# A change to a kernel

A Trainium2 kernel in raw Bass. Each change is traced through the code before it is run; then its result is given, and at the end why.

## The inputs

The reference program's inputs, by name, type and shape:

~~~text
x: float32 [1024, 512]
src: int32 [17408]
dst: int32 [17408]
L0_gnn_W: float32 [512, 512]
L0_gnn_b: float32 [512]
L0_gnn_diffusion_weights: float32 [4]
L0_ffn_Wg: float32 [512, 64]
L0_ffn_bg: float32 [64]
L0_ffn_W1: float32 [64, 512, 256]
L0_ffn_b1: float32 [64, 256]
L0_ffn_W2: float32 [64, 256, 512]
L0_ffn_b2: float32 [64, 512]
L0_ffn_gamma: float32 [512]
L0_ffn_beta: float32 [512]
L1_gnn_W1: float32 [512, 1024]
L1_gnn_att_src1: float32 [8, 128]
L1_gnn_att_dst1: float32 [8, 128]
L1_gnn_b1: float32 [1024]
L1_gnn_W2: float32 [1024, 512]
L1_gnn_att_src2: float32 [8, 64]
L1_gnn_att_dst2: float32 [8, 64]
L1_gnn_b2: float32 [512]
L1_ffn_Wr: float32 [512, 8]
L1_ffn_br: float32 [8]
L1_ffn_W1: float32 [8, 512, 256]
L1_ffn_b1: float32 [8, 256]
L1_ffn_W2: float32 [8, 256, 512]
L1_ffn_b2: float32 [8, 512]
~~~

## The kernel

This version passes the check below. Parts that the changes do not touch are left out, as marked.

~~~python
from contextlib import ExitStack
import concourse.bass as bass
from concourse import mybir
ALU = mybir.AluOpType
ACT = mybir.ActivationFunctionType
F32 = mybir.dt.float32
F32R = mybir.dt.float32r
BF16 = mybir.dt.bfloat16
F16 = mybir.dt.float16
I32 = mybir.dt.int32
U32 = mybir.dt.uint32
X = mybir.AxisListType.X
RMAX = bass.bass_isa.ReduceOp.max
P = 128
KIB = 1024
NEG = -1.0e30
LN_EPS = 1e-5
NEG_SLOPE = 0.2
def build(nc, ins, out):
    x_d, src_d, dst_d = ins["x"], ins["src"], ins["dst"]
    N, D = x_d.shape
    E = src_d.shape[0]
    NT = N // P
    KD = D // P
# ... lines 25 to 29 left out
    HEADS, CH1 = ins["L1_gnn_att_src1"].shape
    CH2 = ins["L1_gnn_att_src2"].shape[1]
    F1 = HEADS * CH1
    KF = F1 // P
    EC = 4
    EP = EC * P
    EQ = E // EP
    assert E % EP == 0 and EQ <= P and N == 8 * P
    ctx = ExitStack()
    with ctx:
        used = []
        def sem(name):
            used.append(nc.alloc_semaphore(name))
            return used[-1]
# ... lines 44 to 49 left out
        def place(name, shape, dt, at):
            return nc.alloc_sbuf_tensor_at(name, shape, dt, offset=BASE + at)
# ... lines 52 to 54 left out
        PS = ctx.enter_context(nc.psum_tensor("PS", [P, 8, 512], F32))
# ... lines 56 to 58 left out
        CT = place("CT", [P, NT, N], F32, 48 * KIB)
        mask = place("mask", [P, NT, N], BF16, 80 * KIB)
        iota = place("iota", [P, N], F16, 96 * KIB)
        ident = place("ident", [P, P], F32, 98 * KIB)
        onesb = place("onesb", [P, P], BF16, 98 * KIB + 512)
        before = place("before", [P, P], BF16, 98 * KIB + 768)
        zerob = place("zerob", [P, 512], BF16, 99 * KIB)
# ... lines 66 to 83 left out
        def bcast(v, n):
            return v.rearrange("(o n) -> o n", o=1).to_broadcast([P, n])
# ... lines 86 to 99 left out
                    def link(ins):
                        n[0] += 1
                        ins.then_inc(s_chain, 1)
                        dve.wait_ge(s_chain, n[0])
# ... lines 104 to 122 left out
                def _(act):
                    act.wait_ge(s_stat, 1)
                    act.activation(sq[:], ve[:], ACT.Sqrt).then_inc(s_sqrt, 1)
                    for t in range(NT):
                        act.wait_ge(s_turned, t + 1)
                        act.copy(xT[:, :, t * P:(t + 1) * P],
                                 PS[:, t % 2, :].rearrange("p (k n) -> p k n", k=KD)).then_inc(s_moved, 1)
# ... lines 130 to 157 left out
        rows = place("rows", [1, 6, NT], F32, 206 * KIB + 256)
# ... lines 159 to 167 left out
        with nc.Block() as block:
            @block.sync
            def _(sp):
                sp.dma_start(dstq[:], dst_d.rearrange("(q e) -> q e", e=EP)).then_inc(s_in_e, 16)
                sp.dma_start(srcq[:], src_d.rearrange("(q e) -> q e", e=EP)).then_inc(s_in_e, 16)
                sp.dma_start(x[:], x_d.rearrange("(t p) d -> p t d", p=P)).then_inc(s_in_x, 16)
                sp.dma_start(W0[:], ins["L0_gnn_W"].rearrange("(k p) n -> p k n", p=P)).then_inc(s_in_w, 16)
                sp.dma_start(b0[:], bcast(ins["L0_gnn_b"], D)).then_inc(s_in_w, 16)
                sp.dma_start(wdiff[:], bcast(ins["L0_gnn_diffusion_weights"], STEPS + 1)).then_inc(s_in_w, 16)
# ... lines 177 to 179 left out
                def link(ins):
                    n[0] += 1
                    ins.then_inc(s_chp, 1)
                    pool.wait_ge(s_chp, n[0])
# ... lines 184 to 204 left out
            def _(dve):
                n = [0]
                def link(ins):
                    n[0] += 1
                    ins.then_inc(s_chain, 1)
                    dve.wait_ge(s_chain, n[0])
# ... lines 211 to 240 left out
                for t in range(NT):
                    first = dve.value_load(rowi[0:1, 0, t:t + 1], min_val=0, max_val=NT * EQ)
# ... lines 243 to 285 left out
            def _(pe):
# ... lines 287 to 296 left out
                for t in range(NT):
                    first = pe.value_load(rowi[0:1, 0, t:t + 1], min_val=0, max_val=NT * EQ)
# ... lines 299 to 331 left out
        s_sum, s_cur, s_hi, s_lo, s_acc = (sem("gnn_" + k) for k in ("sum", "cur", "hi", "lo", "acc"))
        s_chain = sem("gnn_chain")
        s_one, s_ln, s_none, s_log = (sem("gnn_" + k) for k in ("one", "ln", "none", "log"))
# ... lines 335 to 387 left out
                def link(ins):
                    n_link[0] += 1
                    ins.then_inc(s_chain, 1)
                    dve.wait_ge(s_chain, n_link[0])
# ... lines 392 to 421 left out
        def routing(name, X0, K, logits_w, bias_d, b2_d, flat, NB, xs, xln, xT, sb, prefetch):
            s_w, s_log, s_logm, s_exp, s_pick = (sem(f"{name}_{k}") for k in ("w", "logits", "moved", "exp", "pick"))
# ... lines 424 to 430 left out
            first, more, off, offo, nbi = sb["first"], sb["more"], sb["off"], sb["offo"], sb["nbi"]
# ... lines 432 to 437 left out
            with nc.Block() as block:
# ... lines 439 to 489 left out
                def _(dve):
                    n = [0]
                    def link(ins):
                        n[0] += 1
                        ins.then_inc(s_chain, 1)
                        dve.wait_ge(s_chain, n[0])
# ... lines 496 to 518 left out
                    last = dve.tensor_tensor(M[:].rearrange("p t k e -> p (t k) e"),
# ... lines 520 to 555 left out
                    if K > 1:
# ... lines 557 to 562 left out
                        for t in range(NT):
                            last = dve.scalar_tensor_tensor(sw[:, t, :], M[:, t, 1, :], top[:, t, 1:2], sw[:, t, :],
# ... lines 565 to 571 left out
                    rows = cnt if flat else more
# ... lines 573 to 596 left out
        def router_buffers(tag, X0, K, NB, flat, at, scratch=None):
# ... lines 598 to 610 left out
            for group in (names, passing):
                if group is passing:
                    made["end"] = at
                    at = at if scratch is None else scratch
# ... lines 615 to 650 left out
        def wait(eng, s, v):
            if not isinstance(v, int) or v > 0:
                eng.wait_ge(s, v)
# ... lines 654 to 666 left out
        def attention_vectors(pool):
# ... lines 668 to 672 left out
            def fetch(i):
                W_d, _, _, _, k, c = parts[i]
# ... lines 675 to 704 left out
        def experts(tag, blocks, table, W1_d, W2_d, b1_d, xs, ys, rows, loop, s_w, fetched, owner=None,
# ... lines 706 to 721 left out
            s_t, s_tm, s_h, s_hm, s_y, s_ym = (sem(tag + "_" + k) for k in ("t", "tm", "h", "hm", "y", "ym"))
            s_hh, s_hl, s_wh, s_wl = (sem(f"{tag}_{k}") for k in ("hh", "hl", "wh", "wl"))
            s_b1, s_b1t, s_b1m = (sem(tag + "_" + k) for k in ("b1", "b1t", "b1m"))
# ... lines 725 to 728 left out
            with nc.Block() as block:
                @block.gpsimd
                def _(pool):
                    pool.memset(xg[HALF:P, :, :], 0.0).then_inc(s_clear, 1)
                    pool.wait_ge(s_clear, 1)
                    if beside is not None:
                        beside(pool)
                @block.sync
                def _(sp):
                    sp.dma_start(b1s[0:NX, :], b1_d).then_inc(s_b1, 16)
                    def body(e, g, j, last):
                        wait(sp, s_y, e - 3)
                        row = first_row(sp, table, e, rows)
                        load_rows(sp, e, row, j)
                        if not fetched or not isinstance(e, int) or e >= 4:
                            load_weights(sp, W1_d, W2_d, expert(sp, e), j, s_w)
                    sp.wait_ge(s_clear, 1)
                    loop(sp, body)
                @block.tensor
                def _(pe):
# ... lines 749 to 778 left out
                    def body(e, g, j, last):
                        if not last:
                            turn(e + 1, g + 1 if j == 3 else g, (j + 1) % 4)
                        hidden(e, g, j)
                        if not (isinstance(e, int) and e == 0):
                            output(e - 1, (j + 3) % 4)
# ... lines 785 to 787 left out
                def _(act):
# ... lines 789 to 791 left out
                    def body(e, g, j, last):
# ... lines 793 to 795 left out
                        for c in range(HC):
                            a = act.activation(hT[:, j % 2, c, :], PS[:, 2 + j % 2, c * P:(c + 1) * P], ACT.Relu,
                                               bias=b1T[:, c, col])
# ... lines 799 to 805 left out
                    def upper(e, g, j):
                        act.wait_ge(s_w[j], (g + 1) * 32)
                        wait(act, s_y, e - 1)
                        act.copy(w2h[:, j % 2, :, :], w2r[:, j, :, :]).then_inc(s_wh, 1)
                    def store(e, j):
# ... lines 811 to 813 left out
                        wait(act, s_ys, 16 * (e + 1))
                        act.dma_start(ys[bass.ds(row, P), :], yo[:, j, :]).then_inc(s_ys, 16)
# ... lines 816 to 821 left out
                def _(dve):
                    def turned(e, j):
                        dve.wait_ge(s_t, e + 1)
                        wait(dve, s_h, e - 1)
                        dve.tensor_copy(xgT[:, j % 2, :, :].rearrange("p k n -> p (k n)"), PS[:, j % 2, :]
                                        ).then_inc(s_tm, 1)
                    def moved(e, g, j):
                        dve.wait_ge(s_y, e + 1)
                        wait(dve, s_ys, 16 * (e - 2))
                        dve.tensor_copy(yo[:, j, :], PS[:, 4 + j % 2, :]).then_inc(s_ym, 1)
# ... lines 832 to 837 left out
                    def body(e, g, j, last):
# ... lines 839 to 855 left out
        s_next, s_w, s_xg, s_ys = (sem("x1_" + k) for k in ("next", "w", "xg", "ys"))
        s_t, s_tm, s_h, s_hm, s_y, s_ym = (sem("x1_" + k) for k in ("t", "tm", "h", "hm", "y", "ym"))
        with nc.Block() as block:
            def each(eng, body):
                more = eng.value_load(owni[0:1, NO0:NO0 + 1], min_val=0, max_val=NO0)
                with eng.If(more > 0):
                    with eng.Fori(0, more) as j:
                        eng.wait_ge(s_next, j + 1)
                        body(j)
            @block.sync
            def _(sp):
                def body(j):
                    e = sp.value_load(owni[0:1, bass.ds(j, 1)], min_val=0, max_val=NX0 - 1)
                    row = first_row(sp, starti, j, N * TOPK)
                    sp.dma_start(xg[:, 0, :], xs_dram[0][bass.ds(row, P), :]).then_inc(s_xg, 16)
# ... lines 871 to 875 left out
                    sp.dma_start(ys_dram[0][bass.ds(row, P), :], yo[:, 0, :]).then_inc(s_ys, 16)
# ... lines 877 to 881 left out
            def _(pe):
                def body(j):
# ... lines 884 to 889 left out
                    for c in range(HC):
                        for k in range(KD):
                            mm = pe.matmul(PS[:, 2, c * P:(c + 1) * P], w1r[:, 0, k, c * P:(c + 1) * P],
                                           xgT[:, 0, k, :], start=(k == 0), stop=(k == KD - 1))
                    mm.then_inc(s_h, 1)
                    pe.wait_ge(s_hm, j + 1)
# ... lines 896 to 899 left out
                each(pe, body)
            @block.scalar
            def _(act):
                def body(j):
                    e = act.value_load(owni[0:1, bass.ds(j, 1)], min_val=0, max_val=NX0 - 1)
                    act.wait_ge(s_h, j + 1)
                    for c in range(HC):
                        a = act.activation(hT[:, 0, c, :], PS[:, 2, c * P:(c + 1) * P], ACT.Relu,
                                           bias=b1T[:, c, bass.ds(e, 1)])
                    a.then_inc(s_hm, 1)
                each(act, body)
            @block.vector
            def _(dve):
                def body(j):
                    dve.wait_ge(s_t, j + 1)
                    dve.tensor_copy(xgT[:, 0, :, :].rearrange("p k n -> p (k n)"), PS[:, 0, :]).then_inc(s_tm, 1)
                    dve.wait_ge(s_y, j + 1)
                    dve.tensor_copy(yo[:, 0, :], PS[:, 4, :]).then_inc(s_ym, 1)
                each(dve, body)
# ... lines 919 to 924 left out
        s_yb, s_gb = [sem(f"c0_yb{j}") for j in range(4)], sem("c0_gb")
        s_bias, s_sum, s_stat, s_sqrt, s_chain = (sem("c0_" + k) for k in ("bias", "sum", "stat", "sqrt", "chain"))
        s_scale, s_norm, s_beta, s_scaled = (sem("c0_" + k) for k in ("scale", "norm", "beta", "scaled"))
        with nc.Block() as block:
            @block.sync
            def _(sp):
                sp.dma_start(gamma[:], bcast(ins["L0_ffn_gamma"], D)).then_inc(s_gb, 16)
                sp.dma_start(beta[:], bcast(ins["L0_ffn_beta"], D)).then_inc(s_gb, 16)
            @block.gpsimd
            def _(pool):
                for t in range(NT):
                    if t >= 4:
                        pool.wait_ge(s_sum, t - 3)
                    for k in range(TOPK):
                        pool.indirect_dma_start(yb[:, t % 4, k, :], None, ys_dram[0][0:N * TOPK, :], bass.IndirectOffsetOnAxis(
# ... lines 940 to 944 left out
            def _(pe):
                for t in range(NT):
                    if t >= 4:
                        pe.wait_ge(s_sum, t - 3)
                    pe.matmul(PS[:, t % 4, :], r0["swT"][:, t * P:(t + 1) * P], r0["b2s"][:], start=True,
                              stop=True).then_inc(s_bias, 1)
            @block.scalar
            def _(act):
                act.wait_ge(s_stat, 1)
                act.activation(sq[:], ve[:], ACT.Sqrt).then_inc(s_sqrt, 1)
                act.wait_ge(s_scale, 1)
                for t in range(NT):
                    act.activation(o0[:, t, :], o0[:, t, :], ACT.Identity, bias=shift[:, t:t + 1],
                                   scale=rs[:, t:t + 1]).then_inc(s_norm, 1)
            @block.vector
            def _(dve):
                n = [0]
                def link(ins):
                    n[0] += 1
                    ins.then_inc(s_chain, 1)
                    dve.wait_ge(s_chain, n[0])
                top = r0["top"]
                for t in range(NT):
# ... lines 968 to 970 left out
                    link(dve.scalar_tensor_tensor(o0[:, t, :], yb[:, t % 4, 0, :], top[:, t, 0:1], o0[:, t, :],
                                                  ALU.mult, ALU.add))
                    dve.scalar_tensor_tensor(o0[:, t, :], yb[:, t % 4, 1, :], top[:, t, 1:2], o0[:, t, :],
                                             ALU.mult, ALU.add).then_inc(s_sum, 1)
                    dve.wait_ge(s_sum, t + 1)
# ... lines 976 to 980 left out
                link(dve.reciprocal(tq[:], sq[:]))
                link(dve.tensor_tensor(tq[:], tq[:], ve[:], ALU.mult))
                link(dve.tensor_tensor(tq[:], tq[:], sq[:], ALU.add))
                link(dve.tensor_scalar(tq[:], tq[:], 0.5, None, ALU.mult))
                link(dve.reciprocal(rs[:], tq[:]))
                dve.scalar_tensor_tensor(shift[:], mv[:, :, 0], -1.0, rs[:], ALU.mult, ALU.mult).then_inc(s_scale, 1)
                dve.wait_ge(s_gb, 32)
                dve.wait_ge(s_beta, NT)
                for t in range(NT + 1):
                    if t < NT:
                        dve.wait_ge(s_norm, t + 1)
                        dve.tensor_tensor(o0[:, t, :], o0[:, t, :], gamma[:], ALU.mult).then_inc(s_scaled, 1)
                    if t:
# ... lines 994 to 1000 stand in the diff
        b1T2 = place("b1T2", [P, HEADS], F32, 97 * KIB + 512)
        dn = place("dn", [P, 12], F32, 97 * KIB + 544)
        rd = place("rd", [P, 12], F32, 97 * KIB + 608)
        spare = place("spare", [P, HEADS], F32, 97 * KIB + 672)
# ... lines 1005 to 1060 stand in the diff
                            sp.dma_start(b1T2[:], bias_d.rearrange("(h c) -> c h", c=CH)).then_inc(s_bias, 16)
# ... lines 1062 to 1239 stand in the diff
                        n = 2 * HEADS
                        for t in range(NT):
                            n += 2
                            link(dve.tensor_tensor(zo[:, t, :], zo[:, t, :], bias[:], ALU.add), n - 1)
                            link(dve.tensor_reduce(dn[:, 0:1], zo[:, t, :], X, ALU.max), n)
                            dve.tensor_scalar(nmt[:, t:t + 1], dn[:, 0:1], -1.0, None, ALU.mult).then_inc(s_z, 1)
                            dve.wait_ge(s_z, t + 1)
                        dve.wait_ge(s_ln, 1)
                        link(dve.tensor_tensor(ve[:], ve[:], nmt[:], ALU.subtract), n + 1)
                        for t in range(NT):
                            last = dve.scalar_tensor_tensor(x[:, t, :], zo[:, t, :], ve[:, t:t + 1], x[:, t, :],
                                                            ALU.subtract, ALU.add)
                        link(last, n + 2)
                @block.tensor
                def _(pe):
                    for half in range(2):
                        for k in range(KI):
                            mm = pe.matmul(PS[0:2 * HEADS, 4 + half, :], v[:, k, :], xT[:, k, half * 512:(half + 1) * 512],
                                           start=(k == 0), stop=(k == KI - 1))
# ... lines 1259 to 1339 stand in the diff
        xT3 = place("xT3", [P, KD, N], F32, 64 * KIB)
        r1 = router_buffers("r1", NX1, 1, NB1, True, 176 * KIB)
        assert r1["end"] <= ARENA
        phase()
        layernorm("ln3", x, xln3, xT3)
        phase()
        routing("rt1", NX1, 1, ins["L1_ffn_Wr"], ins["L1_ffn_br"], ins["L1_ffn_b2"], True, NB1,
                xs_dram[1], xln3, xT3, r1, lambda sp: None)
        def straight(eng, body):
            for n in range(NB1):
                body(n, n // 4, n % 4, n == NB1 - 1)
        phase()
        experts("x2", NB1, r1["starti"], ins["L1_ffn_W1"], ins["L1_ffn_W2"], ins["L1_ffn_b1"], xs_dram[1],
                ys_dram[1], N, straight, s_w1, False, r1["owni"])
        zb = place("zb", [P, NT, D], F32, 130 * KIB)
        phase()
        s_zb, s_bias, s_sum, s_add, s_out = [sem(f"f_zb{t}") for t in range(NT)], sem("f_bias"), sem("f_sum"), sem("f_add"), sem("f_out")
        with nc.Block() as block:
            @block.sync
            def _(sp):
                for t in range(NT):
                    sp.wait_ge(s_add, t + 1)
                    sp.dma_start(out[t * P:(t + 1) * P, :], x[:, t, :]).then_inc(s_out, 16)
                sp.wait_ge(s_out, 16 * NT)
            @block.gpsimd
            def _(pool):
                for t in range(NT):
                    pool.indirect_dma_start(zb[:, t, :], None, ys_dram[1][0:N, :],
                                            bass.IndirectOffsetOnAxis(r1["posi"][:, t, 0:1], 0)).then_inc(s_zb[t], 16)
            @block.tensor
            def _(pe):
                for t in range(NT):
                    pe.matmul(PS[:, t, :], r1["swT"][:, t * P:(t + 1) * P], r1["b2s"][:], start=True, stop=True
                              ).then_inc(s_bias, 1)
            @block.vector
            def _(dve):
                for t in range(NT):
                    dve.wait_ge(s_zb[t], 16)
                    dve.wait_ge(s_bias, t + 1)
                    dve.tensor_tensor(zb[:, t, :], zb[:, t, :], PS[:, t, :], ALU.add).then_inc(s_sum, 1)
                    dve.wait_ge(s_sum, t + 1)
                    dve.scalar_tensor_tensor(x[:, t, :], zb[:, t, :], r1["gate"][:, t:t + 1], x[:, t, :],
                                             ALU.mult, ALU.add).then_inc(s_add, 1)
_NAMES = ["x", "src", "dst", "L0_gnn_W", "L0_gnn_b", "L0_gnn_diffusion_weights", "L0_ffn_Wg", "L0_ffn_bg",
# ... lines 1384 to 1400 left out
~~~

## The check

Each version is built for the chip and then run in the instruction-level simulator with its race detector on. The run must end, and the outputs must be finite and agree with the reference within bounds. A version can fail by a data race, a semaphore race, a deadlock, NaN or inf, wrong values, a read of memory that it has not written, or a refusal by the build. The simulator fills memory that was never written with NaN and refuses most reads of bytes that still belong to an earlier tile.

## Change 1, to the kernel above

~~~diff
--- before.py
+++ after.py
@@ -994,7 +994,6 @@
                         dve.wait_ge(s_scaled, t)
                         last = dve.tensor_tensor(x[:, t - 1, :], x[:, t - 1, :], o0[:, t - 1, :], ALU.add)
                 link(last)
-        RING = 8
         x2T = place("x2T", [P, KF, N], F32, 16 * KIB)
         ab = place("ab", [P, NT, 2 * HEADS], F32, 96 * KIB + 768)
         as02 = place("as02", [P, NT, HEADS], F32, 97 * KIB + 256)
@@ -1005,56 +1004,47 @@
         mrow = place("mrow", [P, 2, NT], F32, 97 * KIB + 704)
         zx = place("zx", [P, NT], F32, 97 * KIB + 768)
         q4 = place("q4", [P, 2, NT], F32, 97 * KIB + 800)
-        asb = place("asb", [P, N], F32, 102 * KIB)
+        RING = 4
+        PR = 4
+        aTs = place("aTs", [2 * HEADS, N], F32, 102 * KIB)
         masked = place("masked", [P, N], F32, 106 * KIB)
         am = place("am", [P, RING, N], F32, 145 * KIB)
-        aTs = place("aTs", [2 * HEADS, N], F32, 173 * KIB)
-        PT = place("PT", [P, 2, N], F32, 177 * KIB)
+        PT = place("PT", [P, PR, N], F32, 161 * KIB)
         adb = place("adb", [P, 2, N], F32, 185 * KIB)
         qb = place("qb", [P, 2, N], F32, 193 * KIB)
         o1 = place("o1", [P, 9, CH1], F32, 201 * KIB)
+        def wide(first_bank):
+            return PS[:, first_bank:first_bank + 2, :].rearrange("p a n -> p (a n)")
         def attend(tag, KI, CH, xT, W, W_d, v, h, bias_d, adr, qdr, final):
             F = HEADS * CH
             FH = F // 2
             PER = min(512 // (CH + 1), 4)
             NBK = -(-NT // PER)
             SLOPE = 1 / NEG_SLOPE
-            MAXED = {1: (0, 1), 2: (2, 3), 3: (4,), 4: (5,), 5: (6,), 6: (7,)}
-            H_UNITS = tuple(range(NT)) if final else (0, 2, 3, 5, 7, 8, 10, 12)
+            PAIRS = HEADS * NT
+            RELU, ASB = wide(4), wide(6)
+            H_AFTER = {(0, 1): 0, (0, 3): 1, (0, 5): 2, (1, 1): 3, (1, 5): 4, (2, 1): 5, (2, 5): 6, (3, 1): 7}
+            H_MOVED = {(0, 4): 0, (0, 6): 1, (1, 0): 2, (1, 4): 3, (2, 0): 4, (2, 4): 5, (3, 0): 6, (3, 4): 7}
+            MAXED = {2: (0,), 3: (1,), 4: (2,), 5: (3,), 6: (4,), 7: (5, 6)}
+            def h_before(hd, s):
+                return sum(at < (hd, s) for at in H_AFTER)
             if final:
-                bias = place(tag + "_bias", [P, F], F32, 133 * KIB)
-                zo = place(tag + "_zo", [P, NT, F], F32, 16 * KIB)
-                zt = place(tag + "_zt", [P, 2, F], F32, 135 * KIB)
-                hs = place(tag + "_hs", [P, 2, NT, CH + 1], F32, 201 * KIB)
-                oT = place(tag + "_oT", [CH + 1, N], F32, 129 * KIB)
+                bias = place(tag + "_bias", [P, F], F32, 16 * KIB)
+                zo = place(tag + "_zo", [P, NT, F], F32, 129 * KIB)
+                zt = place(tag + "_zt", [P, 2, F], F32, 18 * KIB)
+                oT = place(tag + "_oT", [CH + 1, N], F32, 201 * KIB)
             s_in, s_w = [sem(f"{tag}_rows{j}") for j in range(2)], [sem(f"{tag}_w{j}") for j in range(2)]
             s_a, s_am, s_row, s_b, s_bm, s_h, s_hm, s_ones, s_as, s_max, s_q, s_qc, s_qrow = (
                 sem(f"{tag}_{k}") for k in ("a", "am", "row", "b", "bm", "h", "hm", "ones", "as", "max", "q", "qc",
                                             "qrow"))
             s_bias, s_relu, s_sum, s_all, s_exp, s_O, s_ev, s_tr, s_xm, s_chain = (
                 sem(f"{tag}_{k}") for k in ("bias", "relu", "sum", "scores", "exp", "O", "ev", "tr", "xm", "chain"))
-            s_hs, s_oT, s_z, s_ze, s_ln = (sem(f"{tag}_{k}") for k in ("hs", "oT", "z", "ze", "ln"))
-            early = [asb[:], am[:, 6, :]]
-            def pairs(eng, body):
-                body(0, False)
-                with eng.Fori(1, HEADS // 2 - 1) as g:
-                    body(g, False)
-                body(HEADS // 2 - 1, True)
-            def one(h):
-                return slice(h, h + 1) if isinstance(h, int) else bass.ds(h, 1)
-            def of(tensor, s, h):
-                return tensor[:, s, h:h + 1] if isinstance(h, int) else tensor[:, s, bass.ds(h, 1)]
-            def ahead(g, k, d, last):
-                if k + d < 2 * NT:
-                    return g, k + d
-                return None if last else (g + 1, k + d - 2 * NT)
-            def first(g, k):
-                return isinstance(g, int) and g == 0 and k < NT
+            s_oT, s_z, s_ze, s_ln = (sem(f"{tag}_{k}") for k in ("oT", "z", "ze", "ln"))
             with nc.Block() as block:
                 @block.sync
                 def _(sp):
                     for half in range(2):
-                        sp.dma_start(W[:, :, half * FH:(half + 1) * FH], W_d.rearrange(
+                        sp.dma_start(W[half][:], W_d.rearrange(
                             "(k p) n -> p k n", p=P)[:, :, half * FH:(half + 1) * FH]).then_inc(s_w[half], 16)
                     if not final:
                         with nc.allow_non_contiguous_dma(reason="one value per head and partition"):
@@ -1062,178 +1052,153 @@
                     sp.wait_ge(s_am, 1)
                     sp.dma_start(adr, aTs[:]).then_inc(s_row, 16)
                     sp.wait_ge(s_row, 16)
-                    sp.dma_start(early[0], bcast(adr[0], N)).then_inc(s_as, 16)
-                    sp.wait_ge(s_as, 16)
-                    sp.dma_start(early[1], bcast(adr[1], N)).then_inc(s_as, 16)
-                    sp.wait_ge(s_as, 32)
                     for hd in range(HEADS):
+                        if hd >= 2:
+                            sp.wait_ge(s_exp, NT * (hd - 1))
+                        sp.dma_start(adb[:, hd % 2, :], bcast(adr[HEADS + hd], N)).then_inc(s_in[hd % 2], 16)
                         sp.wait_ge(s_q, hd + 1)
                         with nc.allow_non_contiguous_dma(reason="one value per tile and partition"):
                             sp.dma_start(qdr[hd].rearrange("(t p) -> p t", p=P), q4[:, hd % 2, :]).then_inc(s_qrow, 16)
-                        if hd >= 1 and hd + 1 < HEADS:
-                            sp.dma_start(asb[:], bcast(adr[hd + 1], N)).then_inc(s_as, 16)
                         sp.wait_ge(s_qrow, 16 * (hd + 1))
-                        if hd >= 2:
-                            sp.wait_ge(s_exp, NT * (hd - 1))
-                        sp.dma_start(adb[:, hd % 2, :], bcast(adr[HEADS + hd], N)).then_inc(s_in[hd % 2], 16)
                         sp.dma_start(qb[:, hd % 2, :], bcast(qdr[hd], N)).then_inc(s_in[hd % 2], 16)
-                        if final and hd == 2:
+                        if final and hd == 4:
                             sp.wait_ge(s_hm, 2 * NT)
                             sp.dma_start(bias[:], bcast(bias_d, F)).then_inc(s_bias, 16)
-                def rows_in(eng, g, k):
-                    eng.wait_ge(s_in[k // NT], (g + 1) * 32)
+                def rows_in(eng, hd):
+                    eng.wait_ge(s_in[hd % 2], (hd // 2 + 1) * 32)
+                @block.gpsimd
+                def _(pool):
+                    pool.memset(h[:, :, :, CH:CH + 1], 1.0).then_inc(s_ones, 1)
+                    for k in range(PAIRS):
+                        hd, s = k // NT, k % NT
+                        if s == 0:
+                            rows_in(pool, hd)
+                        wait(pool, s_exp, k - RING + 1)
+                        pool.tensor_tensor(am[:, k % RING, :], CT[:, s, :], qb[:, hd % 2, :], ALU.add
+                                           ).then_inc(s_sum, 1)
                 @block.scalar
                 def _(act):
-                    def relu(g, k):
-                        if k % NT == 0:
-                            rows_in(act, g, k)
-                        wait(act, s_exp, 16 * g + k - RING + 1)
-                        act.activation(am[:, k % RING, :], adb[:, k // NT, :], ACT.Relu, bias=of(ab, k % NT, 2 * g + k // NT)
+                    def relu(k):
+                        hd, s = k // NT, k % NT
+                        if s == 0:
+                            rows_in(act, hd)
+                        wait(act, s_all, k)
+                        act.activation(RELU, adb[:, hd % 2, :], ACT.Relu, bias=ab[:, s, hd:hd + 1]
                                        ).then_inc(s_relu, 1)
-                    def exp(g, k):
-                        act.wait_ge(s_all, 16 * g + k + 1)
-                        wait(act, s_O, 16 * g + k - 1)
-                        act.activation(PT[:, k % 2, :], am[:, k % RING, :], ACT.Exp, bias=of(as02, k % NT, 2 * g + k // NT),
+                    def exp(k):
+                        hd, s = k // NT, k % NT
+                        act.wait_ge(s_all, k + 1)
+                        wait(act, s_O, k - PR + 1)
+                        act.activation(PT[:, k % PR, :], am[:, k % RING, :], ACT.Exp, bias=as02[:, s, hd:hd + 1],
                                        scale=1 - NEG_SLOPE).then_inc(s_exp, 1)
-                    def moved(hd, parity):
+                    def moved(hd):
                         act.wait_ge(s_O, NT * hd + NT)
                         wait(act, s_tr, hd)
-                        act.copy(oT[:], PS[0:CH + 1, 2 * parity:2 * parity + 2, :].rearrange("p a n -> p (a n)")
-                                 ).then_inc(s_oT, 1)
-                    def out(hd):
-                        act.wait_ge(s_tr, hd + 1)
-                        act.activation(x2T[:, one(hd), :].rearrange("p o n -> p (o n)"),
-                                       PS[:, 6:8, :].rearrange("p a n -> p (a n)"), ACT.Relu,
-                                       bias=b1T2[:, one(hd)]).then_inc(s_xm, 1)
+                        act.copy(oT[:], PS[0:CH + 1, 0:2, :].rearrange("p a n -> p (a n)")).then_inc(s_oT, 1)
+                    def out(hd, half):
+                        act.wait_ge(s_tr, 2 * hd + half + 1)
+                        act.activation(x2T[:, hd, half * 512:(half + 1) * 512], PS[:, 3, :], ACT.Relu,
+                                       bias=b1T2[:, hd:hd + 1]).then_inc(s_xm, 1)
                     def h_moved(half, t, bank):
                         act.wait_ge(s_h, half * NT + t + 1)
                         act.copy(h[:, t, half * HEADS // 2:(half + 1) * HEADS // 2, 0:CH],
                                  PS[:, bank, 0:FH].rearrange("p (h c) -> p h c", c=CH)).then_inc(s_hm, 1)
-                    def body(g, last):
-                        for k in range(2 * NT):
-                            if u := ahead(g, k, 6, last):
-                                relu(*u)
-                            exp(g, k)
-                            if isinstance(g, int) and g == 0 and k in H_UNITS:
-                                h_moved(1, H_UNITS.index(k), 7)
-                            if final and k % NT == 2 and not first(g, k):
-                                moved(2 * g + k // NT - 1, (k // NT + 1) % 2)
-                            if not final and k % NT == 1 and not (isinstance(g, int) and g == 0):
-                                out(2 * g + k // NT - 2)
                     act.wait_ge(s_a, 1)
                     act.copy(aTs[:], PS[0:2 * HEADS, 4:6, :].rearrange("p a n -> p (a n)")).then_inc(s_am, 1)
                     for t in range(NT):
                         h_moved(0, t, t % 2)
                     if not final:
                         act.wait_ge(s_bias, 16)
-                    act.wait_ge(s_row, 16)
-                    act.wait_ge(s_b, 1)
-                    act.wait_ge(s_max, 2 * NT)
-                    for k in range(6):
-                        relu(0, k)
-                    pairs(act, body)
+                    act.wait_ge(s_bm, 2)
+                    relu(0)
+                    for k in range(PAIRS):
+                        hd, s = k // NT, k % NT
+                        if k + 1 < PAIRS:
+                            relu(k + 1)
+                        exp(k)
+                        if (hd, s) in H_MOVED:
+                            h_moved(1, H_MOVED[hd, s], 3)
+                        if final and s == 1 and hd:
+                            moved(hd - 1)
+                        if not final and s == 6 and hd:
+                            out(hd - 1, 0)
+                        if not final and s == 1 and hd >= 2:
+                            out(hd - 2, 1)
                     if not final:
-                        out(HEADS - 2)
-                        out(HEADS - 1)
+                        out(HEADS - 2, 1)
+                        out(HEADS - 1, 0)
+                        out(HEADS - 1, 1)
                     else:
-                        moved(HEADS - 1, 1)
+                        moved(HEADS - 1)
                         for t in range(NT):
                             act.wait_ge(s_z, t + 1)
                             act.activation(zt[:, t % 2, :], zo[:, t, :], ACT.Exp, bias=nmt[:, t:t + 1],
                                            accum_out=sq[:, t:t + 1]).then_inc(s_ze, 1)
                             act.wait_ge(s_ze, t + 1)
                         act.activation(ve[:], sq[:], ACT.Ln).then_inc(s_ln, 1)
-                @block.gpsimd
-                def _(pool):
-                    pool.memset(h[:, :, :, CH:CH + 1], 1.0).then_inc(s_ones, 1)
-                    def staged(hd, parity):
-                        wait(pool, s_O, NT * (hd - 1))
-                        pool.tensor_copy(hs[:, parity, :, :], h[:, :, one(hd), :].rearrange("p t o c -> p (t o) c")
-                                         ).then_inc(s_hs, 1)
-                    if final:
-                        pool.wait_ge(s_ones, 1)
-                        pool.wait_ge(s_hm, NT)
-                        staged(0, 0)
-                    def body(g, last):
-                        for k in range(2 * NT):
-                            if k % NT == 0:
-                                rows_in(pool, g, k)
-                            if final and k % NT == 5 and not (last and k > NT):
-                                if isinstance(g, int) and g == 0 and k > NT:
-                                    pool.wait_ge(s_hm, 2 * NT)
-                                staged(2 * g + k // NT + 1, (k // NT + 1) % 2)
-                            pool.wait_ge(s_relu, 16 * g + k + 1)
-                            pool.tensor_tensor(am[:, k % RING, :], am[:, k % RING, :], qb[:, k // NT, :], ALU.add
-                                               ).then_inc(s_sum, 1)
-                    pairs(pool, body)
                 @block.vector
                 def _(dve):
                     def link(ins, n, s=s_chain):
                         ins.then_inc(s, 1)
                         dve.wait_ge(s, n)
-                    def maxed(hd, t, parity, rows):
+                    def maxed(hd, t):
                         if t == 0:
-                            dve.wait_ge(s_as, 16 * (hd + 1))
+                            dve.wait_ge(s_as, hd + 1)
                         wait(dve, s_max, NT * hd + t)
                         dve.memset(spare[:, t:t + 1], 0.0)
-                        dve.tensor_tensor_reduce(masked[:], rows, mask[:, t, :], 1.0, -3.0e38, ALU.add, ALU.max,
-                                                 mrow[:, parity, t:t + 1]).then_inc(s_max, 1)
-                    def q(hd, parity):
+                        dve.tensor_tensor_reduce(masked[:], ASB, mask[:, t, :], 1.0, -3.0e38, ALU.add, ALU.max,
+                                                 mrow[:, hd % 2, t:t + 1]).then_inc(s_max, 1)
+                    def q(hd):
                         dve.wait_ge(s_max, NT * hd + NT)
-                        a_dst = ab[:, :, HEADS + hd:HEADS + hd + 1] if isinstance(hd, int) else \
-                            ab[:, :, bass.ds(HEADS + hd, 1)]
-                        a_dst = a_dst.rearrange("p t o -> p (t o)")
-                        link(dve.tensor_tensor(zx[:], mrow[:, parity, :], a_dst, ALU.add), 3 * hd + 1, s_qc)
+                        a_dst = ab[:, :, HEADS + hd:HEADS + hd + 1].rearrange("p t o -> p (t o)")
+                        link(dve.tensor_tensor(zx[:], mrow[:, hd % 2, :], a_dst, ALU.add), 3 * hd + 1, s_qc)
                         link(dve.scalar_tensor_tensor(zx[:], zx[:], SLOPE, zx[:], ALU.mult, ALU.max), 3 * hd + 2, s_qc)
                         link(dve.tensor_tensor(zx[:], a_dst, zx[:], ALU.subtract), 3 * hd + 3, s_qc)
                         wait(dve, s_qrow, 16 * (hd - 1))
-                        dve.tensor_scalar(q4[:, parity, :], zx[:], 1 / (SLOPE - 1), None, ALU.mult).then_inc(s_q, 1)
-                    def counted(g, k):
-                        dve.wait_ge(s_sum, 16 * g + k + 1)
-                        dve.tensor_tensor(am[:, k % RING, :], am[:, k % RING, :], CT[:, k % NT, :], ALU.add
-                                          ).then_inc(s_all, 1)
-                    def normed(hd, parity):
+                        dve.tensor_scalar(q4[:, hd % 2, :], zx[:], 1 / (SLOPE - 1), None, ALU.mult).then_inc(s_q, 1)
+                    def counted(k):
+                        dve.wait_ge(s_sum, k + 1)
+                        dve.wait_ge(s_relu, k + 1)
+                        dve.tensor_tensor(am[:, k % RING, :], RELU, am[:, k % RING, :], ALU.add).then_inc(s_all, 1)
+                    def normed(hd):
                         if final:
                             dve.wait_ge(s_tr, hd + 1)
-                            parity = 2
                         else:
                             dve.wait_ge(s_O, NT * hd + NT)
-                        O = PS[:, parity * NBK:(parity + 1) * NBK, 0:PER * (CH + 1)].rearrange(
-                            "p b (t c) -> p b t c", c=CH + 1)
+                        bank = 2 if final else 0
+                        O = PS[:, bank:bank + NBK, 0:PER * (CH + 1)].rearrange("p b (t c) -> p b t c", c=CH + 1)
                         link(dve.tensor_scalar(dn[:, 0:NBK * PER].rearrange("p (b t) -> p b t", t=PER), O[:, :, :, CH],
                                                1e-16, None, ALU.add), 2 * hd + 1)
                         link(dve.reciprocal(rd[:, 0:NBK * PER], dn[:, 0:NBK * PER]), 2 * hd + 2)
                         scale = rd[:, 0:NBK * PER].rearrange("p (b t) -> p b t", t=PER).unsqueeze(3).to_broadcast(
                             [P, NBK, PER, CH])
                         if final:
-                            dst = zo[:, :, hd * CH:(hd + 1) * CH] if isinstance(hd, int) else \
-                                zo[:, :, bass.ds(hd * CH, CH)]
+                            dst = zo[:, :, hd * CH:(hd + 1) * CH]
                         else:
-                            wait(dve, s_tr, hd)
+                            wait(dve, s_tr, 2 * hd)
                             dst = o1[:, 0:NBK * PER, :]
                         dve.tensor_tensor(dst.rearrange("p (b t) c -> p b t c", t=PER), O[:, :, :, 0:CH], scale,
                                           ALU.mult).then_inc(s_ev, 1)
-                    def body(g, last):
-                        for k in range(2 * NT):
-                            parity = k // NT
-                            if not last:
-                                for t in MAXED.get(k % NT, ()):
-                                    maxed(2 * g + parity + 2, t, parity, asb[:])
-                                if k % NT == 6:
-                                    q(2 * g + parity + 2, parity)
-                            counted(g, k)
-                            if k % NT == (7 if final else 7) and not first(g, k):
-                                normed(2 * g + parity - 1, (parity + 1) % 2)
                     dve.wait_ge(s_b, 1)
-                    dve.tensor_copy(ab[:].rearrange("p t h -> p (t h)"), PS[:, 6, 0:NT * 2 * HEADS]).then_inc(s_bm, 1)
+                    dve.tensor_copy(ab[:].rearrange("p t h -> p (t h)"), PS[:, 3, 0:NT * 2 * HEADS]).then_inc(s_bm, 1)
                     dve.wait_ge(s_bm, 1)
-                    dve.tensor_scalar(as02[:], ab[:, :, 0:HEADS], NEG_SLOPE, None, ALU.mult)
+                    dve.tensor_scalar(as02[:], ab[:, :, 0:HEADS], NEG_SLOPE, None, ALU.mult).then_inc(s_bm, 1)
                     for hd in range(2):
                         for t in range(NT):
-                            maxed(hd, t, hd, early[hd])
-                        q(hd, hd)
-                    pairs(dve, body)
-                    normed(HEADS - 1, 1)
+                            maxed(hd, t)
+                        q(hd)
+                    for k in range(PAIRS):
+                        hd, s = k // NT, k % NT
+                        counted(k)
+                        if s == 0 and hd and hd + 1 < HEADS:
+                            maxed(hd + 1, NT - 1)
+                            q(hd + 1)
+                        if hd and s == (4 if final else 1):
+                            normed(hd - 1)
+                        if hd + 2 < HEADS:
+                            for t in MAXED.get(s, ()):
+                                maxed(hd + 2, t)
+                    normed(HEADS - 1)
                     if final:
                         dve.wait_ge(s_ev, HEADS)
                         dve.wait_ge(s_bias, 16)
@@ -1259,81 +1224,99 @@
                     mm.then_inc(s_a, 1)
                     pe.wait_ge(s_am, 1)
                     for t in range(NT):
-                        mm = pe.transpose(PS[:, 6, t * 2 * HEADS:(t + 1) * 2 * HEADS], aTs[:, t * P:(t + 1) * P],
+                        mm = pe.transpose(PS[:, 3, t * 2 * HEADS:(t + 1) * 2 * HEADS], aTs[:, t * P:(t + 1) * P],
                                           ident[0:2 * HEADS, 0:2 * HEADS])
                     mm.then_inc(s_b, 1)
+                    def a_row(hd):
+                        wait(pe, s_max, NT * hd)
+                        for half in range(2):
+                            mm = pe.matmul(PS[:, 6 + half, :], ident[0:2 * HEADS, hd:hd + 1].to_broadcast([2 * HEADS, P]),
+                                           aTs[:, half * 512:(half + 1) * 512], start=True, stop=True)
+                        mm.then_inc(s_as, 1)
                     def h_tile(half, t, bank):
                         for k in range(KI):
                             mm = pe.matmul(PS[:, bank, 0:FH], xT[:, k, t * P:(t + 1) * P],
-                                           W[:, k, half * FH:(half + 1) * FH], start=(k == 0), stop=(k == KI - 1))
+                                           W[half][:, k, :], start=(k == 0), stop=(k == KI - 1))
                         mm.then_inc(s_h, 1)
+                    def gather(hd, s):
+                        if s == 0:
+                            wait(pe, s_ev, hd)
+                            for b in range(NBK):
+                                pe.matmul(PS[:, b, 0:PER * (CH + 1)], onesb[:], zerob[:, 0:PER * (CH + 1)],
+                                          start=True, stop=False)
+                        pe.wait_ge(s_exp, NT * hd + s + 1)
+                        for d in range(NT):
+                            mm = pe.matmul(PS[:, d // PER, (d % PER) * (CH + 1):(d % PER + 1) * (CH + 1)],
+                                           PT[:, (NT * hd + s) % PR, d * P:(d + 1) * P], h[:, s, hd, :], start=False,
+                                           stop=(s == NT - 1 and d in (NT - 1, *range(PER - 1, NT, PER))))
+                        mm.then_inc(s_O, 1)
+                    def columns(hd, s):
+                        if s == 0:
+                            wait(pe, s_oT, hd)
+                        pe.wait_ge(s_exp, NT * hd + s + 1)
+                        for half in range(2):
+                            mm = pe.matmul(PS[0:CH + 1, half, :], h[:, s, hd, :],
+                                           PT[:, (NT * hd + s) % PR, half * 512:(half + 1) * 512], start=(s == 0),
+                                           stop=(s == NT - 1))
+                        mm.then_inc(s_O, 1)
+                    def rows(hd, moved):
+                        pe.wait_ge(s_oT, hd + 1)
+                        wait(pe, s_ev, hd)
+                        wait(pe, s_hm, NT + moved)
+                        for d in range(NT):
+                            mm = pe.transpose(PS[:, 2 + d // PER, (d % PER) * (CH + 1):(d % PER + 1) * (CH + 1)],
+                                              oT[:, d * P:(d + 1) * P], ident[0:CH + 1, 0:CH + 1])
+                        mm.then_inc(s_tr, 1)
+                    def turned(hd, half, moved):
+                        pe.wait_ge(s_ev, hd + 1)
+                        wait(pe, s_xm, 2 * hd + half)
+                        pe.wait_ge(s_hm, NT + moved)
+                        for d in range(NT // 2):
+                            mm = pe.transpose(PS[:, 3, d * P:(d + 1) * P], o1[:, half * NT // 2 + d, :], ident[:])
+                        mm.then_inc(s_tr, 1)
+                    a_row(0)
                     pe.wait_ge(s_w[0], 16)
                     for t in range(NT):
                         wait(pe, s_hm, t - 1)
                         h_tile(0, t, t % 2)
+                        if t == 4:
+                            a_row(1)
                     pe.wait_ge(s_w[1], 16)
                     pe.wait_ge(s_hm, NT)
                     pe.wait_ge(s_ones, 1)
-                    def gather(g, k):
-                        s, parity = k % NT, k // NT
-                        if s == 0:
-                            wait(pe, s_ev, 2 * g + parity - 1)
-                            for b in range(NBK):
-                                pe.matmul(PS[:, parity * NBK + b, 0:PER * (CH + 1)], onesb[:], zerob[:, 0:PER * (CH + 1)],
-                                          start=True, stop=False)
-                        pe.wait_ge(s_exp, 16 * g + k + 1)
-                        moving = h[:, s, one(2 * g + parity), :].rearrange("p o c -> p (o c)")
-                        for d in range(NT):
-                            mm = pe.matmul(PS[:, parity * NBK + d // PER, (d % PER) * (CH + 1):(d % PER + 1) * (CH + 1)],
-                                           PT[:, k % 2, d * P:(d + 1) * P], moving, start=False,
-                                           stop=(s == NT - 1 and d in (NT - 1, *range(PER - 1, NT, PER))))
-                        mm.then_inc(s_O, 1)
-                    def columns(g, k):
-                        s, parity = k % NT, k // NT
-                        if s == 0:
-                            pe.wait_ge(s_hs, 2 * g + parity + 1)
-                            wait(pe, s_oT, 2 * g + parity - 1)
-                        pe.wait_ge(s_exp, 16 * g + k + 1)
-                        for half in range(2):
-                            mm = pe.matmul(PS[0:CH + 1, 2 * parity + half, :], hs[:, parity, s, :],
-                                           PT[:, k % 2, half * 512:(half + 1) * 512], start=(s == 0),
-                                           stop=(s == NT - 1))
-                        mm.then_inc(s_O, 1)
-                    def rows(hd):
-                        pe.wait_ge(s_oT, hd + 1)
-                        wait(pe, s_ev, hd)
-                        for d in range(NT):
-                            mm = pe.transpose(PS[:, 2 * NBK + d // PER, (d % PER) * (CH + 1):(d % PER + 1) * (CH + 1)],
-                                              oT[:, d * P:(d + 1) * P], ident[0:CH + 1, 0:CH + 1])
-                        mm.then_inc(s_tr, 1)
-                    def turned(hd):
-                        pe.wait_ge(s_ev, hd + 1)
-                        wait(pe, s_xm, hd)
-                        for d in range(NT):
-                            mm = pe.transpose(PS[:, 6 + d // 4, (d % 4) * P:(d % 4 + 1) * P], o1[:, d, :], ident[:])
-                        mm.then_inc(s_tr, 1)
-                    def body(g, last):
-                        for k in range(2 * NT):
-                            if isinstance(g, int) and g == 0 and k in H_UNITS:
-                                wait(pe, s_hm, NT + H_UNITS.index(k))
-                                h_tile(1, H_UNITS.index(k), 7)
-                            columns(g, k) if final else gather(g, k)
-                            if final and k % NT == 4 and not first(g, k):
-                                rows(2 * g + k // NT - 1)
-                            if not final and k % NT == 7 and not first(g, k):
-                                if isinstance(g, int) and g == 0:
-                                    pe.wait_ge(s_hm, 2 * NT)
-                                turned(2 * g + k // NT - 1)
-                    pairs(pe, body)
-                    rows(HEADS - 1) if final else turned(HEADS - 1)
+                    pe.wait_ge(s_bm, 1)
+                    turns = 0
+                    for k in range(PAIRS):
+                        hd, s = k // NT, k % NT
+                        if s == 0 and hd + 2 < HEADS:
+                            a_row(hd + 2)
+                        columns(hd, s) if final else gather(hd, s)
+                        if (hd, s) in H_AFTER:
+                            t = H_AFTER[hd, s]
+                            wait(pe, s_hm, NT + t)
+                            if final:
+                                wait(pe, s_ev, hd if s > 2 else hd - 1)
+                            else:
+                                wait(pe, s_xm, turns)
+                            h_tile(1, t, 3)
+                        if final and s == 2 and hd:
+                            rows(hd - 1, h_before(hd, s))
+                        if not final and s in (3, 7) and hd:
+                            turned(hd - 1, s // 7, h_before(hd, s))
+                            turns += 1
+                    if final:
+                        rows(HEADS - 1, NT)
+                    else:
+                        turned(HEADS - 1, 0, NT)
+                        turned(HEADS - 1, 1, NT)
         phase()
         layernorm("ln2", x, xln, xT)
         h1 = place("h1", [P, NT, HEADS, CH1 + 1], F32, 112 * KIB)
-        W1t = place("W1t", [P, KD, F1], F32, 16 * KIB)
+        W1t = [place(f"W1t{j}", [P, KD, F1 // 2], F32, at * KIB) for j, at in ((0, 16), (1, 177))]
         phase()
         attend("a1", KD, CH1, xT, W1t, ins["L1_gnn_W1"], v1, h1, ins["L1_gnn_b1"], a_dram[0], q_dram[0], False)
         h2 = place("h2", [P, NT, HEADS, CH2 + 1], F32, 112 * KIB)
-        W2t = place("W2t", [P, KF, HEADS * CH2], F32, 129 * KIB)
+        W2t = [place(f"W2t{j}", [P, KF, HEADS * CH2 // 2], F32, at * KIB) for j, at in ((0, 129), (1, 177))]
         phase()
         attend("a2", KF, CH2, x2T, W2t, ins["L1_gnn_W2"], v2, h2, ins["L1_gnn_b2"], a_dram[1], q_dram[1], True)
         xln3 = place("xln3", [P, NT, D], F32, 48 * KIB)
~~~

### Trace

1. Inventory, in diff order.
 - Buffers: `asb` goes; `RING` 4; `aTs` moves to 102 KiB; `PT` has four slots at 161.
 - New PSUM views: `RELU` (banks 4, 5) and `ASB` (6, 7).
 - Final stage: `bias` 16, `zt` 18, `zo` 129, `oT` 201; `hs` goes. `W` becomes two tensors.
 - SP loads `adb` before `s_q`; the broadcast DMAs into `asb` go.
 - Pool adds `CT` and `qb`; ACT writes relu to PSUM; DVE sums the two.
 - `maxed`, `q` and `normed` are rescheduled; bank 3 serves the `ab` transposes, `h_tile(1)` and `turned`.
 - PE gains `a_row`; loops are unrolled; W1t/W2t halves sit at 16/177 and 129/177.

2. Shapes. `rearrange(... k=KD)` over 512 columns gives KD=4, D=512. `x2T[:, hd, :]` takes transposed 128-channel tiles, so CH1=128 and KF=HEADS. `x2T` at 16 KiB up to `CT` at 48 fits HEADS=8. The final `zo` is added to `x`, so F=512, CH2=64. PAIRS=64.

3. Space. `h1` is 8·8·129·4 = 33024 B, 112 to 144.25 KiB. `am` 145–161, `PT` 161–177, W half 1 177–185, `adb` 185–193, `qb` 193–201, `o1` 201–205.5. `aTs` 102–106 meets `masked` at 106. `h2` ends at 128.25 and W2t0 is 129–137; `zo` is 129–145. No live pair overlaps here.

4. Does `x2T` overwrite weights or `xT`? `x2T[:,0,:]` lands on W1t0 at 16 KiB, but `out(0, 0)` waits `s_tr`, raised by PE after all `h_tile(0, ...)`. Half 1 is at 177. `xT`'s placement is left out. The last h tile is at (3,1), and outs before then reach heads 0 and 1 only, bytes 16–24 KiB, which were W1t bytes in the passing kernel and so not `xT`. Later outs follow turns PE issues after that tile.

5. Final-stage aliases. `bias` and `zt` cover old `x2T`, the input of attend a2. SP waits `s_hm, 2 * NT`, so every h tile is finished. `zo` covers W2t0; `normed(0)` waits `s_tr` ≥ 1, from PE after half 0's tiles.

6. `a_row`. Stationary `ident[0:16, hd:hd+1]` broadcast to 128 columns, moving `aTs` halves: K=16, output 512 fp32, one bank each, every partition receiving row hd. `aTs` is written before `s_am`, which PE waited. `wait(pe, s_max, NT * hd)` protects `ASB`: a_row(0) none, a_row(1) 8, a_row(2) 16, a_row(7) 56. DVE waits `s_as, hd + 1`. Is each DVE op legal? `maxed` reads PSUM `ASB` and SBUF `mask`; `counted` reads PSUM `RELU` and SBUF `am`. The Trainium skill's PSUM page limits VectorE to one PSUM tensor input, which both keep. Pool touches only `CT`, `qb`, `am`.

7. Rings. `relu(k)` waits `s_all` ≥ k, so `RELU` was consumed. `relu(0)` waits `s_bm` ≥ 2, after `s_b`, hence after the `aTs` copy of banks 4, 5. Pool for k=4 waits `s_exp` ≥ 1, freeing slot 0; k=63 waits 60. `exp(4)` waits `s_O` ≥ 1, freeing PT slot 0; `exp(63)` waits 60. `s_bm` reaches 2 only after both `ab` and `as02`.

8. Row DMAs. Both loads raise `s_in[hd%2]` by 16 and consumers need 32 per use. Head 2's `adb` waits `s_exp` ≥ 8, which implies ACT and Pool both passed 32 and finished head 0. So no increment of the next round can fill an earlier one. `q4` reuse waits `s_qrow` ≥ 16·(hd−1).

9. Max schedule. Heads 0, 1 run before the loop; head 2's t=0..6 run at s=2..7 of head 0, t=7 and `q(2)` at k=8. Head 7's seven run in head 5, its t=7 and `q(7)` at k=48. Counts are contiguous, 64 in all. Can PE at (1,0) stall? `a_row(3)` needs `s_max` 24, after `counted(8)`. That needs relu(8) and sum(8), needing `s_all` ≥ 8 and `s_exp` ≥ 5; neither needs PE past k=7. DVE at k=10 then needs `s_as` 4, now raised.

10. Bank 3, stage a1. NBK=3 puts gather in banks 0–2. The first h tile follows `s_bm` ≥ 1.
 - (1,3): turned(0,0) needs `s_hm` ≥ 12. ACT moves t=3 at (1,4) after exp(12), which needs `s_O` ≥ 9 and `s_all` ≥ 13. PE has finished k=11, so it advances.
 - (1,5): the tile needs `s_xm` ≥ 1, from out(0,0) at ACT (1,6), whose exp(14) needs `s_O` ≥ 11; PE has 14.
 - (1,7): needs `s_hm` ≥ 13, moved at ACT (2,0). exp(16) needs `s_O` ≥ 13 and counted(16), which precedes DVE's normed(1) at k=17.
 - (2,7) needs 15, from (3,0); (3,3) needs 16, from (3,4), with `s_O` ≥ 25 against 28.
 No cycle appears.

11. `normed` in a1 at s=1. `gather(1,0)` waits `s_ev` ≥ 1. DVE k=9 needs relu(9), issued before exp(8), and sum(9) with `s_exp` ≥ 6, then `s_O` ≥ 8. All are reachable. Overwriting `o1` waits `s_tr` ≥ 2·hd, both halves of the previous head. At the end turned(7,0) needs `s_xm` ≥ 14, met by out(6,1) after the loop; turned(7,1) needs 15.

12. Stage a2. Columns use banks 0, 1; rows use 2, 3. rows(2) at (3,2) needs `s_hm` ≥ 16, moved at ACT (3,4) after relu(29) and exp(28). Does `normed(2)` at DVE (3,4) close a cycle through `s_tr` ≥ 3? `counted(28)` is issued before it and raises `s_all` to 29, enough for both ACT steps; exp(28) needs `s_O` ≥ 25 and PE has 27. ACT moves t=7, rows proceeds, normed follows. h tiles at (1,5), (2,5) wait `s_ev` ≥ 1, 2; at (2,1), (3,1) ≥ 1, 2. So DVE's read of bank 3 is over each time. `columns(hd,0)` waits `s_oT` ≥ hd, and `moved` waits `s_tr` ≥ hd before reusing `oT`.

13. Reading order of `h`. Heads 4–7 are half 1; PE holds `s_hm` ≥ 16 by (3,3) in a1 and (3,2) in a2, before k=32. The ones column has `s_ones`. The ninth `o1` slot divides zero by 1e-16, finite.

14. Values. The three-term sum is only reordered, the reused row equals the former broadcast, and `s_chain` still reaches 16 before the final tail's 17.

15. Weighing. No fault found. The riskiest access is bank 3 shared by four users, with the tight a2 wait at (3,2), closed by `counted(28)` standing ahead of `normed(2)`. Residual doubt lies in the step-0 fp32 stationary operand and left-out placements. The forecast is a pass.

Verdict before the run: it passes the check (chance of passing: 83 in 100).

### Result

The version passed the check. It also gave the right result on a Trainium2 chip.

## Why change 1 passed

A near version read memory that it had not written, or went out of bounds:

~~~text
RuntimeError: Attempt to read data for sbuf tensor W1t_6655 (id: 134) accessed memory that's potentially conflicting with
  - x2T_6514 (line 51, 
~~~

From that version to this one (the hunks that bear on the fault; 2 others are left out):

~~~diff
--- before.py
+++ after.py
@@ -1005,10 +1005,10 @@
         zx = place("zx", [P, NT], F32, 97 * KIB + 768)
         q4 = place("q4", [P, 2, NT], F32, 97 * KIB + 800)
-        RING = 6
+        RING = 4
         PR = 4
         aTs = place("aTs", [2 * HEADS, N], F32, 102 * KIB)
         masked = place("masked", [P, N], F32, 106 * KIB)
         am = place("am", [P, RING, N], F32, 145 * KIB)
-        PT = place("PT", [P, PR, N], F32, 169 * KIB)
+        PT = place("PT", [P, PR, N], F32, 161 * KIB)
         adb = place("adb", [P, 2, N], F32, 185 * KIB)
         qb = place("qb", [P, 2, N], F32, 193 * KIB)
@@ -1045,5 +1045,5 @@
                 def _(sp):
                     for half in range(2):
-                        sp.dma_start(W[:, :, half * FH:(half + 1) * FH], W_d.rearrange(
+                        sp.dma_start(W[half][:], W_d.rearrange(
                             "(k p) n -> p k n", p=P)[:, :, half * FH:(half + 1) * FH]).then_inc(s_w[half], 16)
                     if not final:
@@ -1237,5 +1237,5 @@
                         for k in range(KI):
                             mm = pe.matmul(PS[:, bank, 0:FH], xT[:, k, t * P:(t + 1) * P],
-                                           W[:, k, half * FH:(half + 1) * FH], start=(k == 0), stop=(k == KI - 1))
+                                           W[half][:, k, :], start=(k == 0), stop=(k == KI - 1))
                         mm.then_inc(s_h, 1)
                     def gather(hd, s):
@@ -1313,9 +1313,9 @@
         layernorm("ln2", x, xln, xT)
         h1 = place("h1", [P, NT, HEADS, CH1 + 1], F32, 112 * KIB)
-        W1t = place("W1t", [P, KD, F1], F32, 16 * KIB)
+        W1t = [place(f"W1t{j}", [P, KD, F1 // 2], F32, at * KIB) for j, at in ((0, 16), (1, 177))]
         phase()
         attend("a1", KD, CH1, xT, W1t, ins["L1_gnn_W1"], v1, h1, ins["L1_gnn_b1"], a_dram[0], q_dram[0], False)
         h2 = place("h2", [P, NT, HEADS, CH2 + 1], F32, 112 * KIB)
-        W2t = place("W2t", [P, KF, HEADS * CH2], F32, 129 * KIB)
+        W2t = [place(f"W2t{j}", [P, KF, HEADS * CH2 // 2], F32, at * KIB) for j, at in ((0, 129), (1, 177))]
         phase()
         attend("a2", KF, CH2, x2T, W2t, ins["L1_gnn_W2"], v2, h2, ins["L1_gnn_b2"], a_dram[1], q_dram[1], True)
~~~

The change spreads the half-1 weight tiles over heads 0 to 3 (`H_AFTER` ends at `(3, 1): 7`), while ACT already writes `x2T` from `out(0, 0)` at head 1, s=6. `x2T` takes 16 to 48 KiB, so head 0 is written at 16 to 20 KiB and head 1 at 20 to 24.

The near version kept one `W1t` at 16 to 32 KiB. Its half 1 lay in the upper 2 KiB of each 4 KiB k-row: 18–20, 22–24, 26–28, 30–32. `out(0, 1)`, at (2,1), writes 18–20, yet the tiles at (2,1), (2,5) and (3,1) still read there. The message names this pair, `W1t` read against `x2T`; which tile's read stopped the run is not shown.

Here `W1t0` is 16–24 KiB and is read only by `h_tile(0, ...)`, which PE finishes before any `gather`; `out` waits on `s_tr`, raised later. `W1t1` is at 177–185, and `RING = 4` with `PT` at 161–177 frees those bytes.

In the earlier passing kernel the single `W1t` was safe: all half-1 tiles fell in group 0, and `pe.wait_ge(s_hm, 2 * NT)` stood before the first `turned`. The deciding rule, that overlaid bytes need their last read before the first new write, comes from the code's offsets; the message shows the checker enforcing it.

The trace in hindsight. No step that the verdict rests on is false. One clause of step 6 overstates: Pool does not touch only `CT`, `qb` and `am`, for it also runs `pool.memset(h[:, :, :, CH:CH + 1], 1.0)`; `h` is in SBUF too, so the point that Pool keeps off PSUM holds. Step 4 decided it: `out(0, 0)` waits `s_tr`, half 1 is at 177, and outs before the last tile reach only bytes 16–24 KiB, which recounts correctly. Step 3's 33024 B and the ends at 144.25, 128.25 and 205.5 KiB hold. The waits recount too: 12, 13, 15, 16 in step 10, and 25 against 27 in step 12. Step 15 called bank 3 the riskiest access, whereas the near version broke at the bytes of step 4; both are closed. The runs settle the doubt about the stride-0 fp32 stationary operand, in the simulator and on the chip. Step 4 leaned on a left-out placement of `xT`, but through bytes the earlier kernel gave to `W1t`; step 15 names left-out placements as open.

To carry over. When a change spreads the reads of an overlaid buffer over more iterations, list the byte range of each late read, strides included, and check that the new tenant's first write to those bytes waits for it.
